# A change to a kernel

A Trainium2 kernel in Tile for eight cores. Each change is traced through the code before it is run; then its result is given, and at the end why.

## The inputs

From the reference program:

~~~python
kernel_name = 'mk_perceiver_d1_seqx_r2_f9faf3'
~~~

The reference program's inputs, by name, type and shape, before any split over the cores:

~~~text
x: bfloat16 [16, 64, 512]
ctx_1024: bfloat16 [16, 512, 512]
L0_xattn_Wq: bfloat16 [512, 1024]
L0_xattn_bq: bfloat16 [1024]
L0_xattn_Wk: bfloat16 [512, 1024]
L0_xattn_bk: bfloat16 [1024]
L0_xattn_Wv: bfloat16 [512, 1024]
L0_xattn_bv: bfloat16 [1024]
L0_xattn_Wo: bfloat16 [1024, 512]
L0_xattn_bo: bfloat16 [512]
L0_xattn_ln_gamma: bfloat16 [512]
L0_xattn_ln_beta: bfloat16 [512]
L0_attn_Wq: bfloat16 [512, 512]
L0_attn_bq: bfloat16 [512]
L0_attn_Wk: bfloat16 [512, 512]
L0_attn_bk: bfloat16 [512]
L0_attn_Wv: bfloat16 [512, 512]
L0_attn_bv: bfloat16 [512]
L0_attn_Wo: bfloat16 [512, 512]
L0_attn_bo: bfloat16 [512]
L0_ffn_W1: bfloat16 [8, 512, 2048]
L0_ffn_b1: bfloat16 [8, 2048]
L0_ffn_W2: bfloat16 [8, 2048, 512]
L0_ffn_b2: bfloat16 [8, 512]
L0_ffn_Wr: bfloat16 [512, 8]
L0_ffn_br: bfloat16 [8]
~~~

## The kernel

This version passes the check below. Parts that the changes do not touch are left out, as marked.

~~~python
import numpy as np
import concourse.bass as bass
import concourse.tile as tile
from concourse import mybir
from concourse.libnrt import (
    PhysicalAddress,
    get_dma_mask_from_physical,
    logical_to_physical_core_id,
)
BF = mybir.dt.bfloat16
F32 = mybir.dt.float32
I32 = mybir.dt.int32
ACT = mybir.ActivationFunctionType
ALU = mybir.AluOpType
AX = mybir.AxisListType
ALL = ("core_a", "core_b", "hbm")
BIG = 4096.0
def input_shard_spec():
    return {
        "x": (ALL, None, None),
        "ctx_1024": (ALL, None, None),
        "L0_ffn_W1": (("core_a", "core_b"), None, None),
        "L0_ffn_b1": (("core_a", "core_b"), None),
        "L0_ffn_W2": (("core_a", "core_b"), None, None),
        "L0_ffn_b2": (("core_a", "core_b"), None),
    }
def _consts():
    import ml_dtypes
    ident = np.eye(128)
    tri = np.triu(np.ones((128, 128)), 1)
    ones = np.ones((128, 128))
    iota = np.tile(np.arange(128)[None, :], (128, 1))
    cb = np.concatenate([ident, tri, ones, iota], axis=1).astype(ml_dtypes.bfloat16)
# ... lines 34 to 44 left out
    cf = np.concatenate(
        [np.tile(a, (4, 1)) for a in (cos * s, sin * s, cos, sin)], axis=1
    ).astype(np.float32)
    return cb, cf
def _route(arm, targets):
    first = arm.logical - arm.logical % 8
    node4 = arm.node_id_4 & 1
# ... lines 52 to 67 left out
def kernel(tc, ins, outs):
# ... lines 69 to 71 left out
    cb_d = nc.inline_tensor(cb_np, name="cb_table")
    cf_d = nc.inline_tensor(cf_np, name="cf_table")
    out = outs[0]
    ins = {k: v[tuple(slice(None) for _ in v.shape)] for k, v in ins.items()}
    out = out[tuple(slice(None) for _ in out.shape)]
    import contextlib
    with contextlib.ExitStack() as st:
        const = st.enter_context(tc.tile_pool(name="const", bufs=1))
        wpool = st.enter_context(tc.tile_pool(name="wpool", bufs=1))
        keep = st.enter_context(tc.tile_pool(name="keep", bufs=1))
        small = st.enter_context(tc.tile_pool(name="small", bufs=4))
        xallf = keep.tile([128, 4, 264], F32, name="xallf")
        xall = xallf[:, :, 0:256].bitcast(BF)
        prt = keep.tile([128, 4, 512], BF, name="prt")
        fin = keep.tile([128, 8, 512], BF, name="fin")
        nc.gpsimd.memset(fin[:], 0.0)
        cc = st.enter_context(
            tc.collective(replica_groups=groups, shared_outs=[xallf[:], prt[:], fin[:]], sems=3)
        )
        cb = const.tile([128, 512], BF, name="cb")
        cf = const.tile([128, 256], F32, name="cf")
        nc.scalar.dma_start(out=cb[:], in_=cb_d[:, :])
        ident, tri, ones, iota = (cb[:, i * 128 : (i + 1) * 128] for i in range(4))
        xin = keep.tile([128, 512], BF, name="xin")
        nc.sync.dma_start(out=xin[:], in_=ins["x"].rearrange("b s d -> (b s) d"))
        ctxn = wpool.tile([128, 8, 512], BF, name="ctxn")
        ctx_v = ins["ctx_1024"].rearrange("b (r p) d -> p (b r) d", p=128)
        wkq = wpool.tile([128, 2, 4, 1024], BF, name="wkq", tag="wkq")
        wk = wkq[:, 0, :, :]
        wq = wkq[:, 1, :, :]
        wk_v = ins["L0_xattn_Wk"].rearrange("(k p) n -> p k n", p=128)
        nc.sync.dma_start(out=ctxn[:, 0:4, :], in_=ctx_v[:, 0:4, :])
        nc.sync.dma_start(out=wk[:, :, 0:512], in_=wk_v[:, :, 0:512])
        brow = const.tile([128, 128], BF, name="brow")
        nc.gpsimd.memset(brow[:], 0.0)
        boff = 0
        bpos = {}
        for nm, rows in (
            ("L0_xattn_bq", 8),
# ... lines 111 to 113 left out
        ):
            nc.scalar.dma_start(
                out=brow[boff : boff + rows, :], in_=ins[nm].rearrange("(r f) -> r f", f=128)
            )
            bpos[nm] = boff
            boff += rows
        bpos["b1"] = boff
        nc.scalar.dma_start(
            out=brow[boff : boff + 32, :],
            in_=ins["L0_ffn_b1"].rearrange("e (r f) -> (e r) f", f=128),
        )
        nc.sync.dma_start(out=ctxn[:, 4:8, :], in_=ctx_v[:, 4:8, :])
        nc.sync.dma_start(out=wk[:, :, 512:1024], in_=wk_v[:, :, 512:1024])
        nc.sync.dma_start(out=wq, in_=ins["L0_xattn_Wq"].rearrange("(k p) n -> p k n", p=128))
        wv = wpool.tile([128, 4, 1024], BF, name="wv")
        nc.sync.dma_start(out=wv[:], in_=ins["L0_xattn_Wv"].rearrange("(k p) n -> p k n", p=128))
        wo = wpool.tile([128, 8, 512], BF, name="wo")
        nc.sync.dma_start(out=wo[:], in_=ins["L0_xattn_Wo"].rearrange("(k p) n -> p k n", p=128))
        def bcast(nm, ap):
            t = const.tile([128, 512], BF, name=nm)
            nc.scalar.dma_start(out=t[:], in_=ap.unsqueeze(0).to_broadcast([128, 512]))
            return t
        bo_b = bcast("bo_b", ins["L0_xattn_bo"])
        ga_b = bcast("ga_b", ins["L0_xattn_ln_gamma"])
        be_b = bcast("be_b", ins["L0_xattn_ln_beta"])
        abo_b = bcast("abo_b", ins["L0_attn_bo"])
        b2_b = [bcast(f"b2_b{e}", ins["L0_ffn_b2"][e, :]) for e in range(2)]
        nc.scalar.dma_start(out=cf[:], in_=cf_d[:, :])
        aw = {}
        for nm in ("Wq", "Wk", "Wv", "Wo"):
            t = wpool.tile([128, 4, 512], BF, name="a" + nm)
            nc.sync.dma_start(
                out=t[:], in_=ins["L0_attn_" + nm].rearrange("(k p) n -> p k n", p=128)
            )
            aw[nm] = t
        abr = const.tile([1, 2, 2, 512], BF, name="abr")
        nc.scalar.dma_start(out=abr[:, 0, 0, :], in_=ins["L0_attn_bq"].unsqueeze(0))
        nc.scalar.dma_start(out=abr[:, 1, 0, :], in_=ins["L0_attn_bk"].unsqueeze(0))
        wr = const.tile([128, 4, 8], BF, name="wr")
        nc.scalar.dma_start(out=wr[:], in_=ins["L0_ffn_Wr"].rearrange("(k p) n -> p k n", p=128))
        brr = const.tile([1, 8], BF, name="brr")
        nc.scalar.dma_start(out=brr[:], in_=ins["L0_ffn_br"].unsqueeze(0))
        w1 = []
        w2 = []
        def load_w1(e):
            t = wpool.tile([128, 4, 2048], BF, name=f"w1_{e}")
            w1.append(t)
            v = ins["L0_ffn_W1"][e, :, :].rearrange("(k p) n -> p k n", p=128)
            nc.sync.dma_start(out=t[:], in_=v)
        def load_w2(e, tag):
            t = wpool.tile([128, 16, 512], BF, name=f"w2_{e}", tag=tag)
            w2.append(t)
            v = ins["L0_ffn_W2"][e, :, :].rearrange("(k p) n -> p k n", p=128)
            nc.sync.dma_start(out=t[:], in_=v)
        load_w1(0)
        load_w2(0, "w2a")
        load_w1(1)
        asw = {}
        for i, nm in enumerate(("Wq", "Wk")):
            t = wpool.tile([128, 4, 512], BF, name="s" + nm)
            src = aw[nm][:].rearrange("p k (c two) -> p (k c) two", two=2)
            dst = t[:].rearrange("p k (c two) -> p (k c) two", two=2)
            nc.gpsimd.tensor_copy(out=dst[:, :, 0], in_=src[:, :, 1])
            nc.gpsimd.tensor_copy(out=dst[:, :, 1], in_=src[:, :, 0])
            asw[nm] = t
            src = abr[:, i, 0, :].rearrange("p (c two) -> p c two", two=2)
            dst = abr[:, i, 1, :].rearrange("p (c two) -> p c two", two=2)
            nc.gpsimd.tensor_copy(out=dst[:, :, 0], in_=src[:, :, 1])
            nc.gpsimd.tensor_copy(out=dst[:, :, 1], in_=src[:, :, 0])
        mhalf = const.tile([128, 1], F32, name="mhalf")
        nc.gpsimd.memset(mhalf[:], -0.5)
        def ln_stats(src):
            stt = small.tile([128, 6], F32, name="stt")
            nc.vector.bn_stats(out=stt[:], in_=src)
            mv = small.tile([128, 2], F32, name="mv")
            nc.vector.bn_aggr(out=mv[:], in_=stt[:])
            rstd = small.tile([128, 1], F32, name="rstd")
            nc.vector.tensor_scalar_add(out=rstd[:], in0=mv[:, 1:2], scalar1=1e-5)
            nc.gpsimd.tensor_tensor(out=rstd[:], in0=rstd[:], in1=mhalf[:], op=ALU.pow)
            return mv, rstd
        def normalize(dst, src, mv, rstd):
            nc.vector.tensor_scalar(
                out=dst, in0=src, scalar1=mv[:, 0:1], scalar2=rstd[:],
                op0=ALU.subtract, op1=ALU.mult,
            )
        x1 = keep.tile([128, 512], F32, name="x1")
        with (
            tc.tile_pool(name="xa", bufs=1) as xa,
            tc.tile_pool(name="xw", bufs=3) as xw,
            tc.tile_pool(name="pp", bufs=3, space=bass.MemoryType.PSUM) as pp,
            tc.tile_pool(name="pt", bufs=2, space=bass.MemoryType.PSUM) as ptp,
            tc.tile_pool(name="ps", bufs=2, space=bass.MemoryType.PSUM) as psp,
            tc.tile_pool(name="po", bufs=1, space=bass.MemoryType.PSUM) as pop,
        ):
            bt_ps = ptp.tile([128, 128], BF, name="bt_ps", tag="tr")
            nc.tensor.transpose(bt_ps[:], brow[:], ident)
            bt = const.tile([128, 128], F32, name="bt")
            nc.vector.tensor_copy(out=bt[:], in_=bt_ps[:])
            bq8 = const.tile([128, 8], F32, name="bq8")
            nc.vector.tensor_scalar_mul(bq8[:], bt[:, 0:8], 0.125)
            mv, rstd = ln_stats(xin[:])
            xn = xa.tile([128, 512], F32, name="xn")
            normalize(xn[:], xin[:], mv, rstd)
            xnb = xa.tile([128, 512], BF, name="xnb")
            nc.vector.tensor_copy(out=xnb[:], in_=xn[:])
            xnT = xa.tile([128, 4, 128], BF, name="xnT")
            tp = ptp.tile([128, 4, 128], BF, name="tp", tag="tr")
            for k in range(4):
                nc.tensor.transpose(tp[:, k, :], xnb[:, k * 128 : (k + 1) * 128], ident)
            nc.vector.tensor_scalar_mul(out=xnT[:], in0=tp[:], scalar1=0.125)
            ctxT = xa.tile([128, 4, 1024], BF, name="ctxT")
            for r in range(8):
                tp = ptp.tile([128, 4, 128], BF, name="tp", tag="tr")
                for k in range(4):
                    nc.tensor.transpose(tp[:, k, :], ctxn[:, r, k * 128 : (k + 1) * 128], ident)
                (nc.vector.tensor_copy if r % 2 else nc.scalar.copy)(
                    out=ctxT[:, :, r * 128 : (r + 1) * 128], in_=tp[:]
                )
            qbd = xa.tile([128, 8, 2, 128], BF, name="qbd")
            nc.gpsimd.memset(qbd[:], 0.0)
            for jj in range(2):
                qp = pp.tile([128, 4, 2, 64], F32, name="qp", tag="big")
# ... lines 236 to 244 left out
                for h in range(2):
                    pr = slice(64 * h, 64 * h + 64)
                    nc.vector.tensor_tensor(
                        out=qbd[pr, jj * 4 : jj * 4 + 4, :, 64 * h : 64 * h + 64],
                        in0=qp[pr, :, :, :],
                        in1=bq8[pr, jj * 4 : jj * 4 + 4].unsqueeze(2).unsqueeze(3).to_broadcast([64, 4, 2, 64]),
                        op=ALU.add,
                    )
            V = xa.tile([128, 8, 1024], BF, name="V")
            oT = xa.tile([128, 8, 128], BF, name="oT")
            ev = 0
            for b in range(2):
                for r in range(4):
                    rr = b * 4 + r
                    for hf in range(2):
                        vp = pp.tile([128, 512], F32, name="vp", tag="big")
                        for k in range(4):
                            nc.tensor.matmul(
                                vp[:],
                                lhsT=ctxT[:, k, rr * 128 : (rr + 1) * 128],
                                rhs=wv[:, k, hf * 512 : (hf + 1) * 512],
                                start=k == 0,
                                stop=k == 3,
                            )
                        (nc.vector.tensor_copy if ev % 2 else nc.scalar.copy)(
                            out=V[:, rr, hf * 512 : (hf + 1) * 512], in_=vp[:]
                        )
                        ev += 1
                for j in range(8):
                    kp = pp.tile([128, 512], F32, name="kp", tag="big")
                    for k in range(4):
                        nc.tensor.matmul(
                            kp[:],
                            lhsT=wk[:, k, j * 128 : (j + 1) * 128],
                            rhs=ctxT[:, k, b * 512 : (b + 1) * 512],
                            start=k == 0,
                            stop=k == 3,
                        )
                    kc = xw.tile([128, 512], BF, name="kc")
                    bkc = bt[:, bpos["L0_xattn_bk"] + j : bpos["L0_xattn_bk"] + j + 1]
                    if ev % 2:
                        nc.vector.tensor_scalar_add(out=kc[:], in0=kp[:], scalar1=bkc)
                    else:
                        nc.scalar.activation(out=kc[:], in_=kp[:], func=ACT.Identity, bias=bkc)
                    ev += 1
                    sp = psp.tile([128, 512], F32, name="sp", tag="s")
                    nc.tensor.matmul(sp[:], lhsT=qbd[:, j, b, :], rhs=kc[:], start=True, stop=True)
                    nmax = small.tile([128, 1], F32, name="nmax")
                    nc.vector.tensor_reduce(
                        out=nmax[:], in_=sp[:], axis=AX.X, op=ALU.max, negate=True
                    )
                    P = xw.tile([128, 512], BF, name="P")
                    rs = small.tile([128, 1], F32, name="rs")
                    nc.scalar.activation(
                        out=P[:], in_=sp[:], func=ACT.Exp, bias=nmax[:], accum_out=rs[:]
                    )
                    ri = small.tile([128, 1], F32, name="ri")
                    nc.vector.reciprocal(out=ri[:], in_=rs[:])
                    dg = xw.tile([128, 128], BF, name="dg")
                    nc.vector.tensor_scalar_mul(out=dg[:], in0=ident, scalar1=ri[:])
                    pt = psp.tile([128, 4, 128], F32, name="ptt", tag="s")
                    for kt in range(4):
                        nc.tensor.matmul(
                            pt[:, kt, :],
                            lhsT=P[:, kt * 128 : (kt + 1) * 128],
                            rhs=dg[:],
                            start=True,
                            stop=True,
                        )
                    PT = xw.tile([128, 4, 128], BF, name="PT")
                    (nc.vector.tensor_copy if ev % 2 else nc.scalar.copy)(out=PT[:], in_=pt[:])
                    op_ = pop.tile([128, 128], F32, name="op_", tag="o")
                    for kt in range(4):
                        nc.tensor.matmul(
                            op_[:],
                            lhsT=V[:, b * 4 + kt, j * 128 : (j + 1) * 128],
                            rhs=PT[:, kt, :],
                            start=kt == 0,
                            stop=kt == 3,
                        )
                    for h in range(2):
                        pr = slice(64 * h, 64 * h + 64)
                        c0 = bpos["L0_xattn_bv"] + j
                        nc.vector.tensor_scalar_add(
                            out=oT[pr, j, b * 64 : b * 64 + 64],
                            in0=op_[pr, 64 * h : 64 * h + 64],
                            scalar1=bt[pr, c0 : c0 + 1],
                        )
            yp = pp.tile([128, 512], F32, name="yp", tag="big")
            for j in range(8):
                nc.tensor.matmul(yp[:], lhsT=oT[:, j, :], rhs=wo[:, j, :], start=j == 0, stop=j == 7)
            res = xa.tile([128, 512], F32, name="res")
            nc.gpsimd.tensor_add(out=res[:], in0=xn[:], in1=bo_b[:])
            nc.vector.tensor_add(out=res[:], in0=res[:], in1=yp[:])
            mv, rstd = ln_stats(res[:])
            normalize(res[:], res[:], mv, rstd)
            xb = xa.tile([128, 512], F32, name="xb")
            nc.gpsimd.tensor_add(out=xb[:], in0=xin[:], in1=be_b[:])
            nc.vector.tensor_mul(out=res[:], in0=res[:], in1=ga_b[:])
            nc.vector.tensor_add(out=x1[:], in0=res[:], in1=xb[:])
        load_w2(1, "wkq")
        x2 = keep.tile([128, 512], F32, name="x2")
        with (
            tc.tile_pool(name="sa", bufs=1) as sa,
            tc.tile_pool(name="qps", bufs=4, space=bass.MemoryType.PSUM) as qps,
            tc.tile_pool(name="sps", bufs=1, space=bass.MemoryType.PSUM) as sps,
            tc.tile_pool(name="tps", bufs=2, space=bass.MemoryType.PSUM) as tps,
        ):
            mv, rstd = ln_stats(x1[:])
            xnb = sa.tile([128, 512], BF, name="xnb2")
            normalize(xnb[:], x1[:], mv, rstd)
            nc.gpsimd.tensor_add(out=x1[:], in0=x1[:], in1=abo_b[:])
            xnT = sa.tile([128, 4, 192], BF, name="xnT2")
            tp = tps.tile([128, 4, 128], BF, name="tp2", tag="t")
# ... lines 359 to 362 left out
            qb2 = sa.tile([128, 4, 4, 128], BF, name="qb2")
            nc.gpsimd.memset(qb2[:], 0.0)
            k2 = sa.tile([128, 4, 128], BF, name="k2")
            for i, nm in enumerate(("Wq", "Wk")):
                pss = []
                for sw, W in ((0, aw[nm]), (1, asw[nm])):
                    ps = qps.tile([128, 4, 128], F32, name="qk_ps", tag="q")
                    for j in range(4):
# ... lines 371 to 378 left out
                        nc.tensor.matmul(
                            ps[:, j, :],
                            lhsT=abr[:, i, sw, j * 128 : (j + 1) * 128],
                            rhs=ones[0:1, :],
                            start=False,
                            stop=True,
# ... lines 385 to 387 left out
                for sw in range(2):
                    t = sa.tile([128, 4, 2, 64], BF, name=f"rt{i}{sw}")
# ... lines 390 to 411 left out
            vbd = sa.tile([128, 2, 8, 64], BF, name="vbd")
            nc.gpsimd.memset(vbd[:], 0.0)
            for sw in range(2):
                vp = qps.tile([128, 512], F32, name="v2p", tag="q")
# ... lines 416 to 429 left out
            S = sps.tile([128, 16, 64], F32, name="S2")
# ... lines 431 to 439 left out
            mx = small.tile([128, 16], F32, name="mx")
            P2f = sa.tile([128, 16, 64], F32, name="P2f")
            P2 = sa.tile([128, 16, 64], BF, name="P2")
            sm = small.tile([128, 16], F32, name="sm")
# ... lines 444 to 461 left out
            pt2 = sa.tile([128, 8, 128], BF, name="pt2")
            for g in range(2):
                tp = tps.tile([128, 4, 128], BF, name="tp3", tag="t")
# ... lines 465 to 473 left out
            cps = qps.tile([128, 4, 128], F32, name="cps", tag="q")
# ... lines 475 to 483 left out
            cT = sa.tile([128, 4, 128], BF, name="cT")
# ... lines 485 to 491 left out
            yp = qps.tile([128, 512], F32, name="yp2", tag="q")
            for j in range(4):
                nc.tensor.matmul(
                    yp[:], lhsT=cT[:, j, :], rhs=aw["Wo"][:, j, :], start=j == 0, stop=j == 3
                )
            nc.vector.tensor_add(out=x2[:], in0=yp[:], in1=x1[:])
            mv, rstd = ln_stats(x2[:])
            x3 = sa.tile([128, 512], F32, name="x3")
            normalize(x3[:], x2[:], mv, rstd)
            xsf = keep.tile([128, 264], F32, name="xsf")
            xs = xsf[:, 0:256].bitcast(BF)
            nc.scalar.copy(out=xs, in_=x3[:])
            xl = sa.tile([128, 512], BF, name="xl")
            nc.vector.tensor_sub(out=xl[:], in0=x3[:], in1=xs)
            xrT = sa.tile([128, 2, 4, 128], BF, name="xrT")
            for i, src in enumerate((xs, xl[:])):
                tp = tps.tile([128, 4, 128], BF, name="tp4", tag="t")
# ... lines 509 to 511 left out
            lp = qps.tile([128, 8], F32, name="lp", tag="q")
# ... lines 513 to 519 left out
            lg = small.tile([128, 8], F32, name="lg")
            nc.vector.tensor_copy(out=lg[:], in_=lp[:])
            t8 = small.tile([128, 8], F32, name="t8")
            nc.vector.max(out=t8[:], in_=lg[:])
            nm = small.tile([128, 1], F32, name="nm")
            nc.vector.tensor_scalar_mul(nm[:], t8[:, 0:1], -1.0)
            ex = small.tile([128, 8], F32, name="ex")
            nc.scalar.activation(out=ex[:], in_=lg[:], func=ACT.Exp, bias=nm[:])
            we = small.tile([128, 8], F32, name="we")
            wsum = small.tile([128, 1], F32, name="wsum")
# ... lines 530 to 533 left out
            wrc = small.tile([128, 1], F32, name="wrc")
# ... lines 535 to 538 left out
        late = st.enter_context(tc.tile_pool(name="late", bufs=1))
# ... lines 540 to 552 left out
        cc.wait_inc(cc.sems[0], 16, acquire=[xallf[:]])
        ps_ = late.tile([128, 4, 512], BF, name="ps_")
        with (
            tc.tile_pool(name="fm", bufs=1) as fm,
            tc.tile_pool(name="fw", bufs=2) as fw,
            tc.tile_pool(name="acc", bufs=1, space=bass.MemoryType.PSUM) as accp,
            tc.tile_pool(name="gp", bufs=1, space=bass.MemoryType.PSUM) as gp,
            tc.tile_pool(name="hp", bufs=2, space=bass.MemoryType.PSUM) as hpp,
            tc.tile_pool(name="yp", bufs=1, space=bass.MemoryType.PSUM) as ypp,
        ):
            pid = nc.vector.partition_id()
            wv_all = xallf[:, :, 256:264]
            wown = fm.tile([128, 2, 4], F32, name="wown")
# ... lines 566 to 569 left out
            m = fm.tile([128, 2, 5], BF, name="m")
            nc.vector.memset(m[:], 0.0)
            nc.vector.tensor_single_scalar(out=m[:, :, 0:4], in_=wown[:], scalar=0.0, op=ALU.is_gt)
            cum = fm.tile([128, 2, 5], BF, name="cum")
# ... lines 574 to 576 left out
            pp_ = gp.tile([128, 2, 5], F32, name="pp_", tag="g")
# ... lines 578 to 581 left out
            mb = fm.tile([128, 2, 4], F32, name="mb")
# ... lines 583 to 585 left out
            pos = fm.tile([128, 2, 4], F32, name="pos")
            nc.vector.tensor_tensor(out=pos[:], in0=pp_[:, :, 0:4], in1=mb[:], op=ALU.add)
            cnt = fm.tile([128, 2], I32, name="cnt")
# ... lines 589 to 603 left out
            acc = [accp.tile([128, 512], F32, name=f"acc{s}") for s in range(4)]
            def ffn_tile(e, t, first):
                if t:
                    pst = fw.tile([128, 4], F32, name="pst")
# ... lines 608 to 610 left out
                P = fw.tile([128, 4, 128], BF, name="Pg")
                Pw = fw.tile([128, 4, 128], BF, name="Pw")
# ... lines 613 to 621 left out
                g = gp.tile([128, 4, 128], F32, name="gx", tag="g")
# ... lines 623 to 628 left out
                xsel = fw.tile([128, 4, 128], BF, name="xsel")
                nc.vector.tensor_copy(out=xsel[:], in_=g[:])
                hT = fw.tile([128, 16, 128], BF, name="hT")
                for q in range(4):
                    hp_ = hpp.tile([128, 4, 128], F32, name="hp_")
# ... lines 634 to 644 left out
                ct_ps = gp.tile([128, 4, 128], BF, name="ct_ps", tag="g")
                for s in range(4):
                    nc.tensor.transpose(ct_ps[:, s, :], Pw[:, s, :], ident)
                ct = fw.tile([128, 4, 128], BF, name="ct")
                nc.vector.tensor_copy(out=ct[:], in_=ct_ps[:])
                y = ypp.tile([128, 512], F32, name="y")
# ... lines 651 to 654 left out
                yb = fw.tile([128, 512], BF, name="yb")
                nc.vector.tensor_add(out=yb[:], in0=y[:], in1=b2_b[e][:])
# ... lines 657 to 685 left out
        cc.wait_inc(cc.sems[1], 16, acquire=[prt[:]])
        fo = late.tile([128, 512], BF, name="fo")
        t0 = late.tile([128, 512], F32, name="t0")
        t1 = late.tile([128, 512], F32, name="t1")
# ... lines 690 to 693 left out
        for arm in tc.SwitchCoreId([mybir.EngineType.Pool]):
# ... lines 695 to 709 left out
            if me == 0:
                cc.wait_inc(cc.sems[2], 64, acquire=[fin[:]])
        nc.sync.dma_start(
            out=out.rearrange("(r b) s d -> (b s) r d", b=2), in_=fin[:]
        )
~~~

## The check

Each version is built for the chip and then run in the instruction-level simulator with its race detector on. The run must end, and the outputs must be finite and agree with the reference within bounds. A version can fail by a data race, a semaphore race, a deadlock, NaN or inf, wrong values, a read of memory that it has not written, or a refusal by the build. The simulator fills memory that was never written with NaN and refuses most reads of bytes that still belong to an earlier tile. Tile gives a tile its slot at its first write; tiles of one tag take their slots in the order in which the code first writes them, while other ready work may be reordered; a deadlock over slots is found when the kernel is built.

## Change 1, to the kernel above

~~~diff
--- before.py
+++ after.py
@@ -84,26 +84,31 @@
         xall = xallf[:, :, 0:256].bitcast(BF)
         prt = keep.tile([128, 4, 512], BF, name="prt")
         fin = keep.tile([128, 8, 512], BF, name="fin")
-        nc.gpsimd.memset(fin[:], 0.0)
+        nc.vector.memset(fin[:], 0.0)
         cc = st.enter_context(
             tc.collective(replica_groups=groups, shared_outs=[xallf[:], prt[:], fin[:]], sems=3)
         )
         cb = const.tile([128, 512], BF, name="cb")
         cf = const.tile([128, 256], F32, name="cf")
-        nc.scalar.dma_start(out=cb[:], in_=cb_d[:, :])
         ident, tri, ones, iota = (cb[:, i * 128 : (i + 1) * 128] for i in range(4))
         xin = keep.tile([128, 512], BF, name="xin")
-        nc.sync.dma_start(out=xin[:], in_=ins["x"].rearrange("b s d -> (b s) d"))
         ctxn = wpool.tile([128, 8, 512], BF, name="ctxn")
         ctx_v = ins["ctx_1024"].rearrange("b (r p) d -> p (b r) d", p=128)
         wkq = wpool.tile([128, 2, 4, 1024], BF, name="wkq", tag="wkq")
         wk = wkq[:, 0, :, :]
         wq = wkq[:, 1, :, :]
         wk_v = ins["L0_xattn_Wk"].rearrange("(k p) n -> p k n", p=128)
+        wq_v = ins["L0_xattn_Wq"].rearrange("(k p) n -> p k n", p=128)
+        nc.sync.dma_start(out=cb[:], in_=cb_d[:, :])
         nc.sync.dma_start(out=ctxn[:, 0:4, :], in_=ctx_v[:, 0:4, :])
+        nc.sync.dma_start(out=xin[:], in_=ins["x"].rearrange("b s d -> (b s) d"))
         nc.sync.dma_start(out=wk[:, :, 0:512], in_=wk_v[:, :, 0:512])
+        nc.sync.dma_start(out=wq[:, :, 0:512], in_=wq_v[:, :, 0:512])
+        nc.sync.dma_start(out=wk[:, :, 512:1024], in_=wk_v[:, :, 512:1024])
+        nc.sync.dma_start(out=wq[:, :, 512:1024], in_=wq_v[:, :, 512:1024])
+        nc.sync.dma_start(out=ctxn[:, 4:8, :], in_=ctx_v[:, 4:8, :])
         brow = const.tile([128, 128], BF, name="brow")
-        nc.gpsimd.memset(brow[:], 0.0)
+        nc.vector.memset(brow[:], 0.0)
         boff = 0
         bpos = {}
         for nm, rows in (
@@ -112,33 +117,33 @@
             ("L0_xattn_bv", 8),
             ("L0_attn_bv", 4),
         ):
-            nc.scalar.dma_start(
+            nc.gpsimd.dma_start(
                 out=brow[boff : boff + rows, :], in_=ins[nm].rearrange("(r f) -> r f", f=128)
             )
             bpos[nm] = boff
             boff += rows
         bpos["b1"] = boff
-        nc.scalar.dma_start(
+        nc.gpsimd.dma_start(
             out=brow[boff : boff + 32, :],
             in_=ins["L0_ffn_b1"].rearrange("e (r f) -> (e r) f", f=128),
         )
-        nc.sync.dma_start(out=ctxn[:, 4:8, :], in_=ctx_v[:, 4:8, :])
-        nc.sync.dma_start(out=wk[:, :, 512:1024], in_=wk_v[:, :, 512:1024])
-        nc.sync.dma_start(out=wq, in_=ins["L0_xattn_Wq"].rearrange("(k p) n -> p k n", p=128))
-        wv = wpool.tile([128, 4, 1024], BF, name="wv")
-        nc.sync.dma_start(out=wv[:], in_=ins["L0_xattn_Wv"].rearrange("(k p) n -> p k n", p=128))
-        wo = wpool.tile([128, 8, 512], BF, name="wo")
-        nc.sync.dma_start(out=wo[:], in_=ins["L0_xattn_Wo"].rearrange("(k p) n -> p k n", p=128))
-        def bcast(nm, ap):
-            t = const.tile([128, 512], BF, name=nm)
-            nc.scalar.dma_start(out=t[:], in_=ap.unsqueeze(0).to_broadcast([128, 512]))
-            return t
-        bo_b = bcast("bo_b", ins["L0_xattn_bo"])
-        ga_b = bcast("ga_b", ins["L0_xattn_ln_gamma"])
-        be_b = bcast("be_b", ins["L0_xattn_ln_beta"])
-        abo_b = bcast("abo_b", ins["L0_attn_bo"])
-        b2_b = [bcast(f"b2_b{e}", ins["L0_ffn_b2"][e, :]) for e in range(2)]
-        nc.scalar.dma_start(out=cf[:], in_=cf_d[:, :])
+        mhalf = const.tile([128, 1], F32, name="mhalf")
+        nc.vector.memset(mhalf[:], -0.5)
+        warm = const.tile([128, 1], F32, name="warm")
+        nc.scalar.activation(out=warm[:], in_=mhalf[:], func=ACT.Exp)
+        qbd = keep.tile([128, 8, 2, 128], BF, name="qbd")
+        nc.gpsimd.memset(qbd[:], 0.0)
+        wvo = wpool.tile([128, 8192], BF, name="wvo", tag="wvo")
+        wv = wvo[:, 0:4096].rearrange("p (k n) -> p k n", k=4)
+        wo = wvo[:, 4096:8192].rearrange("p (k n) -> p k n", k=8)
+        nc.sync.dma_start(out=wv, in_=ins["L0_xattn_Wv"].rearrange("(k p) n -> p k n", p=128))
+        nc.sync.dma_start(out=wo, in_=ins["L0_xattn_Wo"].rearrange("(k p) n -> p k n", p=128))
+        rowb = const.tile([1, 6, 512], BF, name="rowb")
+        for i, nm in enumerate(("L0_xattn_bo", "L0_attn_bo", "L0_attn_bq", "L0_attn_bk")):
+            nc.gpsimd.dma_start(out=rowb[:, i, :], in_=ins[nm].unsqueeze(0))
+        gb = const.tile([128, 2, 512], BF, name="gb")
+        for i, nm in enumerate(("L0_xattn_ln_gamma", "L0_xattn_ln_beta")):
+            nc.gpsimd.dma_start(out=gb[:, i, :], in_=ins[nm].unsqueeze(0).to_broadcast([128, 512]))
         aw = {}
         for nm in ("Wq", "Wk", "Wv", "Wo"):
             t = wpool.tile([128, 4, 512], BF, name="a" + nm)
@@ -146,17 +151,20 @@
                 out=t[:], in_=ins["L0_attn_" + nm].rearrange("(k p) n -> p k n", p=128)
             )
             aw[nm] = t
-        abr = const.tile([1, 2, 2, 512], BF, name="abr")
-        nc.scalar.dma_start(out=abr[:, 0, 0, :], in_=ins["L0_attn_bq"].unsqueeze(0))
-        nc.scalar.dma_start(out=abr[:, 1, 0, :], in_=ins["L0_attn_bk"].unsqueeze(0))
+        nc.sync.dma_start(out=cf[:], in_=cf_d[:, :])
         wr = const.tile([128, 4, 8], BF, name="wr")
-        nc.scalar.dma_start(out=wr[:], in_=ins["L0_ffn_Wr"].rearrange("(k p) n -> p k n", p=128))
+        nc.gpsimd.dma_start(out=wr[:], in_=ins["L0_ffn_Wr"].rearrange("(k p) n -> p k n", p=128))
         brr = const.tile([1, 8], BF, name="brr")
-        nc.scalar.dma_start(out=brr[:], in_=ins["L0_ffn_br"].unsqueeze(0))
+        nc.gpsimd.dma_start(out=brr[:], in_=ins["L0_ffn_br"].unsqueeze(0))
+        b2_b = const.tile([128, 2, 512], BF, name="b2_b")
+        nc.sync.dma_start(
+            out=b2_b[:].rearrange("p e d -> p (e d)"),
+            in_=ins["L0_ffn_b2"].rearrange("e d -> (e d)").unsqueeze(0).to_broadcast([128, 1024]),
+        )
         w1 = []
         w2 = []
-        def load_w1(e):
-            t = wpool.tile([128, 4, 2048], BF, name=f"w1_{e}")
+        def load_w1(e, tag):
+            t = wpool.tile([128, 4, 2048], BF, name=f"w1_{e}", tag=tag)
             w1.append(t)
             v = ins["L0_ffn_W1"][e, :, :].rearrange("(k p) n -> p k n", p=128)
             nc.sync.dma_start(out=t[:], in_=v)
@@ -165,9 +173,8 @@
             w2.append(t)
             v = ins["L0_ffn_W2"][e, :, :].rearrange("(k p) n -> p k n", p=128)
             nc.sync.dma_start(out=t[:], in_=v)
-        load_w1(0)
+        load_w1(0, "w1a")
         load_w2(0, "w2a")
-        load_w1(1)
         asw = {}
         for i, nm in enumerate(("Wq", "Wk")):
             t = wpool.tile([128, 4, 512], BF, name="s" + nm)
@@ -176,17 +183,16 @@
             nc.gpsimd.tensor_copy(out=dst[:, :, 0], in_=src[:, :, 1])
             nc.gpsimd.tensor_copy(out=dst[:, :, 1], in_=src[:, :, 0])
             asw[nm] = t
-            src = abr[:, i, 0, :].rearrange("p (c two) -> p c two", two=2)
-            dst = abr[:, i, 1, :].rearrange("p (c two) -> p c two", two=2)
+            src = rowb[:, 2 + i, :].rearrange("p (c two) -> p c two", two=2)
+            dst = rowb[:, 4 + i, :].rearrange("p (c two) -> p c two", two=2)
             nc.gpsimd.tensor_copy(out=dst[:, :, 0], in_=src[:, :, 1])
             nc.gpsimd.tensor_copy(out=dst[:, :, 1], in_=src[:, :, 0])
-        mhalf = const.tile([128, 1], F32, name="mhalf")
-        nc.gpsimd.memset(mhalf[:], -0.5)
-        def ln_stats(src):
-            stt = small.tile([128, 6], F32, name="stt")
-            nc.vector.bn_stats(out=stt[:], in_=src)
+        def ln_stats(chunks):
+            stt = small.tile([128, 2, 6], F32, name="stt")
+            for i, c in enumerate(chunks):
+                nc.vector.bn_stats(out=stt[:, i, :], in_=c)
             mv = small.tile([128, 2], F32, name="mv")
-            nc.vector.bn_aggr(out=mv[:], in_=stt[:])
+            nc.vector.bn_aggr(out=mv[:], in_=stt[:, 0 : len(chunks), :])
             rstd = small.tile([128, 1], F32, name="rstd")
             nc.vector.tensor_scalar_add(out=rstd[:], in0=mv[:, 1:2], scalar1=1e-5)
             nc.gpsimd.tensor_tensor(out=rstd[:], in0=rstd[:], in1=mhalf[:], op=ALU.pow)
@@ -199,39 +205,38 @@
         x1 = keep.tile([128, 512], F32, name="x1")
         with (
             tc.tile_pool(name="xa", bufs=1) as xa,
-            tc.tile_pool(name="xw", bufs=3) as xw,
+            tc.tile_pool(name="xw", bufs=4) as xw,
             tc.tile_pool(name="pp", bufs=3, space=bass.MemoryType.PSUM) as pp,
             tc.tile_pool(name="pt", bufs=2, space=bass.MemoryType.PSUM) as ptp,
-            tc.tile_pool(name="ps", bufs=2, space=bass.MemoryType.PSUM) as psp,
-            tc.tile_pool(name="po", bufs=1, space=bass.MemoryType.PSUM) as pop,
+            tc.tile_pool(name="ps", bufs=3, space=bass.MemoryType.PSUM) as psp,
         ):
+            ctxT = xa.tile([128, 4, 1024], BF, name="ctxT")
+            def ctx_transpose(r):
+                tp = ptp.tile([128, 4, 128], BF, name="tp", tag="tr")
+                for k in range(4):
+                    nc.tensor.transpose(tp[:, k, :], ctxn[:, r, k * 128 : (k + 1) * 128], ident)
+                (nc.vector.tensor_copy if r < 4 else nc.scalar.copy)(
+                    out=ctxT[:, :, r * 128 : (r + 1) * 128], in_=tp[:]
+                )
+            for r in range(4):
+                ctx_transpose(r)
+            mv, rstd = ln_stats([xin[:]])
+            xn = xa.tile([128, 512], F32, name="xn")
+            normalize(xn[:], xin[:], mv, rstd)
+            xnb = xa.tile([128, 512], BF, name="xnb")
+            nc.scalar.copy(out=xnb[:], in_=xn[:])
             bt_ps = ptp.tile([128, 128], BF, name="bt_ps", tag="tr")
             nc.tensor.transpose(bt_ps[:], brow[:], ident)
             bt = const.tile([128, 128], F32, name="bt")
             nc.vector.tensor_copy(out=bt[:], in_=bt_ps[:])
             bq8 = const.tile([128, 8], F32, name="bq8")
             nc.vector.tensor_scalar_mul(bq8[:], bt[:, 0:8], 0.125)
-            mv, rstd = ln_stats(xin[:])
-            xn = xa.tile([128, 512], F32, name="xn")
-            normalize(xn[:], xin[:], mv, rstd)
-            xnb = xa.tile([128, 512], BF, name="xnb")
-            nc.vector.tensor_copy(out=xnb[:], in_=xn[:])
             xnT = xa.tile([128, 4, 128], BF, name="xnT")
             tp = ptp.tile([128, 4, 128], BF, name="tp", tag="tr")
             for k in range(4):
                 nc.tensor.transpose(tp[:, k, :], xnb[:, k * 128 : (k + 1) * 128], ident)
             nc.vector.tensor_scalar_mul(out=xnT[:], in0=tp[:], scalar1=0.125)
-            ctxT = xa.tile([128, 4, 1024], BF, name="ctxT")
-            for r in range(8):
-                tp = ptp.tile([128, 4, 128], BF, name="tp", tag="tr")
-                for k in range(4):
-                    nc.tensor.transpose(tp[:, k, :], ctxn[:, r, k * 128 : (k + 1) * 128], ident)
-                (nc.vector.tensor_copy if r % 2 else nc.scalar.copy)(
-                    out=ctxT[:, :, r * 128 : (r + 1) * 128], in_=tp[:]
-                )
-            qbd = xa.tile([128, 8, 2, 128], BF, name="qbd")
-            nc.gpsimd.memset(qbd[:], 0.0)
-            for jj in range(2):
+            def q_proj(jj):
                 qp = pp.tile([128, 4, 2, 64], F32, name="qp", tag="big")
                 for j in range(4):
                     for k in range(4):
@@ -250,98 +255,122 @@
                         in1=bq8[pr, jj * 4 : jj * 4 + 4].unsqueeze(2).unsqueeze(3).to_broadcast([64, 4, 2, 64]),
                         op=ALU.add,
                     )
-            V = xa.tile([128, 8, 1024], BF, name="V")
+            PT = xa.tile([128, 2, 4, 1024], BF, name="PT")
+            pcT = xa.tile([128, 4, 8, 2, 2, 64], BF, name="pcT")
+            kcs = {}
+            Ps = {}
+            def k_proj(i):
+                b, j = divmod(i, 8)
+                kp = pp.tile([128, 512], F32, name="kp", tag="big")
+                for k in range(4):
+                    nc.tensor.matmul(
+                        kp[:],
+                        lhsT=wk[:, k, j * 128 : (j + 1) * 128],
+                        rhs=ctxT[:, k, b * 512 : (b + 1) * 512],
+                        start=k == 0,
+                        stop=k == 3,
+                    )
+                kc = xw.tile([128, 512], BF, name="kc")
+                c0 = bpos["L0_xattn_bk"] + j
+                nc.scalar.activation(
+                    out=kc[:], in_=kp[:], func=ACT.Identity, bias=bt[:, c0 : c0 + 1]
+                )
+                kcs[i] = kc
+            def scores(i):
+                b, j = divmod(i, 8)
+                sp = psp.tile([128, 512], F32, name="sp", tag="s")
+                nc.tensor.matmul(sp[:], lhsT=qbd[:, j, b, :], rhs=kcs.pop(i)[:], start=True, stop=True)
+                nmax = small.tile([128, 1], F32, name="nmax")
+                nc.vector.tensor_reduce(
+                    out=nmax[:], in_=sp[:], axis=AX.X, op=ALU.max, negate=True
+                )
+                P = xw.tile([128, 512], BF, name="P")
+                rs = small.tile([128, 1], F32, name="rs")
+                nc.scalar.activation(
+                    out=P[:], in_=sp[:], func=ACT.Exp, bias=nmax[:], accum_out=rs[:]
+                )
+                ri = small.tile([128, 1], F32, name="ri")
+                nc.vector.reciprocal(out=ri[:], in_=rs[:])
+                nc.vector.tensor_scalar_mul(out=P[:], in0=P[:], scalar1=ri[:])
+                Ps[i] = P
+            def p_transpose(i):
+                b, j = divmod(i, 8)
+                P = Ps.pop(i)
+                pt = ptp.tile([128, 4, 128], BF, name="ptt", tag="tr")
+                for kt in range(4):
+                    nc.tensor.transpose(pt[:, kt, :], P[:, kt * 128 : (kt + 1) * 128], ident)
+                nc.vector.tensor_copy(out=PT[:, b, :, j * 128 : (j + 1) * 128], in_=pt[:])
+            def p_ctx(b, hf, c):
+                pc = pp.tile([128, 512], F32, name="pc", tag="big")
+                for kt in range(4):
+                    nc.tensor.matmul(
+                        pc[:],
+                        lhsT=ctxn[:, b * 4 + kt, c * 128 : (c + 1) * 128],
+                        rhs=PT[:, b, kt, hf * 512 : (hf + 1) * 512],
+                        start=kt == 0,
+                        stop=kt == 3,
+                    )
+                (nc.vector.tensor_copy if c % 2 else nc.scalar.copy)(
+                    out=pcT[:, c, 4 * hf : 4 * hf + 4, :, b, :],
+                    in_=pc[:].rearrange("p (j h q) -> p j h q", j=4, h=2),
+                )
+            for i in range(20):
+                if i < 16:
+                    k_proj(i)
+                if i in (0, 3):
+                    q_proj(i // 3)
+                if 1 <= i < 5:
+                    ctx_transpose(3 + i)
+                if 1 <= i < 17:
+                    scores(i - 1)
+                if 3 <= i < 19:
+                    p_transpose(i - 3)
+                if i >= 16:
+                    for hf in range(2):
+                        p_ctx(0, hf, i - 16)
+            for hf in range(2):
+                for c in range(4):
+                    p_ctx(1, hf, c)
             oT = xa.tile([128, 8, 128], BF, name="oT")
-            ev = 0
-            for b in range(2):
-                for r in range(4):
-                    rr = b * 4 + r
-                    for hf in range(2):
-                        vp = pp.tile([128, 512], F32, name="vp", tag="big")
-                        for k in range(4):
+            c0 = bpos["L0_xattn_bv"]
+            for jj in range(2):
+                op_ = pp.tile([128, 4, 128], F32, name="op_", tag="big")
+                for j in range(4):
+                    for c in range(4):
+                        for h in range(2):
+                            n0 = (4 * jj + j) * 128 + 64 * h
                             nc.tensor.matmul(
-                                vp[:],
-                                lhsT=ctxT[:, k, rr * 128 : (rr + 1) * 128],
-                                rhs=wv[:, k, hf * 512 : (hf + 1) * 512],
-                                start=k == 0,
-                                stop=k == 3,
+                                op_[64 * h : 64 * h + 64, j, :],
+                                lhsT=wv[:, c, n0 : n0 + 64],
+                                rhs=pcT[:, c, 4 * jj + j, h, :, :],
+                                start=c == 0,
+                                stop=c == 3,
                             )
-                        (nc.vector.tensor_copy if ev % 2 else nc.scalar.copy)(
-                            out=V[:, rr, hf * 512 : (hf + 1) * 512], in_=vp[:]
-                        )
-                        ev += 1
+                nc.vector.tensor_tensor(
+                    out=oT[:, 4 * jj : 4 * jj + 4, :],
+                    in0=op_[:],
+                    in1=bt[:, c0 + 4 * jj : c0 + 4 * jj + 4].unsqueeze(2).to_broadcast([128, 4, 128]),
+                    op=ALU.add,
+                )
+            xb = xa.tile([128, 512], F32, name="xb")
+            nc.gpsimd.tensor_add(out=xb[:], in0=xin[:], in1=gb[:, 1, :])
+            res = xa.tile([128, 512], F32, name="res")
+            yp = pp.tile([128, 512], F32, name="yp", tag="big")
+            for hf in range(2):
+                cs = slice(256 * hf, 256 * hf + 256)
+                nc.tensor.matmul(yp[:, cs], lhsT=ones[0:1, :], rhs=rowb[:, 0, cs], start=True, stop=False)
                 for j in range(8):
-                    kp = pp.tile([128, 512], F32, name="kp", tag="big")
-                    for k in range(4):
-                        nc.tensor.matmul(
-                            kp[:],
-                            lhsT=wk[:, k, j * 128 : (j + 1) * 128],
-                            rhs=ctxT[:, k, b * 512 : (b + 1) * 512],
-                            start=k == 0,
-                            stop=k == 3,
-                        )
-                    kc = xw.tile([128, 512], BF, name="kc")
-                    bkc = bt[:, bpos["L0_xattn_bk"] + j : bpos["L0_xattn_bk"] + j + 1]
-                    if ev % 2:
-                        nc.vector.tensor_scalar_add(out=kc[:], in0=kp[:], scalar1=bkc)
-                    else:
-                        nc.scalar.activation(out=kc[:], in_=kp[:], func=ACT.Identity, bias=bkc)
-                    ev += 1
-                    sp = psp.tile([128, 512], F32, name="sp", tag="s")
-                    nc.tensor.matmul(sp[:], lhsT=qbd[:, j, b, :], rhs=kc[:], start=True, stop=True)
-                    nmax = small.tile([128, 1], F32, name="nmax")
-                    nc.vector.tensor_reduce(
-                        out=nmax[:], in_=sp[:], axis=AX.X, op=ALU.max, negate=True
-                    )
-                    P = xw.tile([128, 512], BF, name="P")
-                    rs = small.tile([128, 1], F32, name="rs")
-                    nc.scalar.activation(
-                        out=P[:], in_=sp[:], func=ACT.Exp, bias=nmax[:], accum_out=rs[:]
-                    )
-                    ri = small.tile([128, 1], F32, name="ri")
-                    nc.vector.reciprocal(out=ri[:], in_=rs[:])
-                    dg = xw.tile([128, 128], BF, name="dg")
-                    nc.vector.tensor_scalar_mul(out=dg[:], in0=ident, scalar1=ri[:])
-                    pt = psp.tile([128, 4, 128], F32, name="ptt", tag="s")
-                    for kt in range(4):
-                        nc.tensor.matmul(
-                            pt[:, kt, :],
-                            lhsT=P[:, kt * 128 : (kt + 1) * 128],
-                            rhs=dg[:],
-                            start=True,
-                            stop=True,
-                        )
-                    PT = xw.tile([128, 4, 128], BF, name="PT")
-                    (nc.vector.tensor_copy if ev % 2 else nc.scalar.copy)(out=PT[:], in_=pt[:])
-                    op_ = pop.tile([128, 128], F32, name="op_", tag="o")
-                    for kt in range(4):
-                        nc.tensor.matmul(
-                            op_[:],
-                            lhsT=V[:, b * 4 + kt, j * 128 : (j + 1) * 128],
-                            rhs=PT[:, kt, :],
-                            start=kt == 0,
-                            stop=kt == 3,
-                        )
-                    for h in range(2):
-                        pr = slice(64 * h, 64 * h + 64)
-                        c0 = bpos["L0_xattn_bv"] + j
-                        nc.vector.tensor_scalar_add(
-                            out=oT[pr, j, b * 64 : b * 64 + 64],
-                            in0=op_[pr, 64 * h : 64 * h + 64],
-                            scalar1=bt[pr, c0 : c0 + 1],
-                        )
-            yp = pp.tile([128, 512], F32, name="yp", tag="big")
-            for j in range(8):
-                nc.tensor.matmul(yp[:], lhsT=oT[:, j, :], rhs=wo[:, j, :], start=j == 0, stop=j == 7)
-            res = xa.tile([128, 512], F32, name="res")
-            nc.gpsimd.tensor_add(out=res[:], in0=xn[:], in1=bo_b[:])
-            nc.vector.tensor_add(out=res[:], in0=res[:], in1=yp[:])
-            mv, rstd = ln_stats(res[:])
-            normalize(res[:], res[:], mv, rstd)
-            xb = xa.tile([128, 512], F32, name="xb")
-            nc.gpsimd.tensor_add(out=xb[:], in0=xin[:], in1=be_b[:])
-            nc.vector.tensor_mul(out=res[:], in0=res[:], in1=ga_b[:])
-            nc.vector.tensor_add(out=x1[:], in0=res[:], in1=xb[:])
+                    nc.tensor.matmul(yp[:, cs], lhsT=oT[:, j, :], rhs=wo[:, j, cs], start=False, stop=j == 7)
+                nc.vector.tensor_add(out=res[:, cs], in0=xn[:, cs], in1=yp[:, cs])
+            mv, rstd = ln_stats([res[:, 0:256], res[:, 256:512]])
+            nc.vector.scalar_tensor_tensor(
+                out=res[:], in0=res[:], scalar=mv[:, 0:1], in1=gb[:, 0, :],
+                op0=ALU.subtract, op1=ALU.mult,
+            )
+            nc.vector.scalar_tensor_tensor(
+                out=x1[:], in0=res[:], scalar=rstd[:], in1=xb[:], op0=ALU.mult, op1=ALU.add
+            )
+        load_w1(1, "wvo")
         load_w2(1, "wkq")
         x2 = keep.tile([128, 512], F32, name="x2")
         with (
@@ -350,10 +379,9 @@
             tc.tile_pool(name="sps", bufs=1, space=bass.MemoryType.PSUM) as sps,
             tc.tile_pool(name="tps", bufs=2, space=bass.MemoryType.PSUM) as tps,
         ):
-            mv, rstd = ln_stats(x1[:])
+            mv, rstd = ln_stats([x1[:]])
             xnb = sa.tile([128, 512], BF, name="xnb2")
             normalize(xnb[:], x1[:], mv, rstd)
-            nc.gpsimd.tensor_add(out=x1[:], in0=x1[:], in1=abo_b[:])
             xnT = sa.tile([128, 4, 192], BF, name="xnT2")
             tp = tps.tile([128, 4, 128], BF, name="tp2", tag="t")
             for k in range(4):
@@ -378,7 +406,7 @@
                             )
                         nc.tensor.matmul(
                             ps[:, j, :],
-                            lhsT=abr[:, i, sw, j * 128 : (j + 1) * 128],
+                            lhsT=rowb[:, 2 + i + 2 * sw, j * 128 : (j + 1) * 128],
                             rhs=ones[0:1, :],
                             start=False,
                             stop=True,
@@ -490,12 +518,13 @@
                 op=ALU.add,
             )
             yp = qps.tile([128, 512], F32, name="yp2", tag="q")
+            nc.tensor.matmul(yp[:], lhsT=ones[0:1, :], rhs=rowb[:, 1, :], start=True, stop=False)
             for j in range(4):
                 nc.tensor.matmul(
-                    yp[:], lhsT=cT[:, j, :], rhs=aw["Wo"][:, j, :], start=j == 0, stop=j == 3
+                    yp[:], lhsT=cT[:, j, :], rhs=aw["Wo"][:, j, :], start=False, stop=j == 3
                 )
             nc.vector.tensor_add(out=x2[:], in0=yp[:], in1=x1[:])
-            mv, rstd = ln_stats(x2[:])
+            mv, rstd = ln_stats([x2[:]])
             x3 = sa.tile([128, 512], F32, name="x3")
             normalize(x3[:], x2[:], mv, rstd)
             xsf = keep.tile([128, 264], F32, name="xsf")
@@ -653,7 +682,7 @@
                         y[:], lhsT=hT[:, ht, :], rhs=w2[e][:, ht, :], start=ht == 0, stop=ht == 15
                     )
                 yb = fw.tile([128, 512], BF, name="yb")
-                nc.vector.tensor_add(out=yb[:], in0=y[:], in1=b2_b[e][:])
+                nc.vector.tensor_add(out=yb[:], in0=y[:], in1=b2_b[:, e, :])
                 for s in range(4):
                     nc.tensor.matmul(
                         acc[s][:], lhsT=ct[:, s, :], rhs=yb[:], start=first, stop=True,
~~~

### Trace

1. Inventory, in diff order.
 - Memsets of `fin` and `brow` go to `nc.vector`.
 - `cb`, `xin`, `ctxn`, and `wk`/`wq` halves are reordered on sync; bias rows move to gpsimd DMAs.
 - New `mhalf` position, `warm`, and `qbd` in `keep`.
 - `wv` and `wo` become views of `wvo` (tag "wvo"); `rowb`, `gb` and a single `b2_b` replace the bias tiles.
 - `load_w1` takes a tag; `ln_stats` takes chunks.
 - Cross attention becomes a 20-trip pipeline through `PT`, `pcT` and `op_`; pools are xw 4, pp 3, ptp 2, psp 3.
 - `yp` is done in halves with a bias row; the norm tail is fused.
 - `load_w1(1, "wvo")` comes late; `rowb` replaces `abr` and `abo_b`.

2. Memsets and loads. `fin` is zeroed before `tc.collective(... shared_outs=[..., fin[:]] ...)`, now by another engine. Could a peer's write meet the memset? Tile tracks `fin` and makes the semaphores. The send code is left out, so only the printed order is known: memset first, collective entry next. `brow` is zeroed on Vector, then filled by gpsimd DMAs; write-after-write on one tile is tracked. None of these DMAs transposes, accumulates or casts, so either queue kind is legal.

3. New names. `rowb` rows: 0 bo, 1 attn bo, 2 bq, 3 bk by DMA; 4 and 5 from `dst = rowb[:, 4 + i, :]`, swapped. The reader `2 + i + 2 * sw` gives 2, 4 for i=0 and 3, 5 for i=1, all written. `gb[:, 0]` is gamma and `gb[:, 1]` beta. `b2_b` is written flat as 1024 and read `b2_b[:, e, :]`, which matches e-major order. `warm` reads `mhalf`, written the line before; nobody reads `warm`.

4. Space. const loses 6144 (six broadcasts) + 4096 (`abr`) and gains 6144 + 2048 + 2048 plus `warm`: level. wpool loses 16384, since `w1_1` shares with `wvo`; both are 16384 bytes (8192 bf16). keep gains 4096. xa was 38912; now 2048+1024+1024+8192+16384+16384+2048+2048+2048 = 51200, so +12288. xw was 3 x 3328 = 9984, now 4 x 2048 = 8192. During cross attention the net is -1792 apart from a few small tiles, such as the larger `stt`, and later phases are lower still. PSUM: 3+2+3 = 8 banks, all of them.

5. Pipeline trips.
 - Before the loop, `ctx_transpose` 0..3 fills `ctxT` columns 0..511.
 - i=0: `k_proj(0)`, `q_proj(0)` fills `qbd` j 0..3 for both b.
 - i=1: `k_proj(1)`, `ctx_transpose(4)`, `scores(0)`.
 - i=3: `k_proj(3)`, `q_proj(1)`, `ctx_transpose(6)`, `scores(2)`, `p_transpose(0)`.
 - i=5: `scores(4)`, the first use of j=4, follows `q_proj(1)`.
 - i=8: `k_proj(8)` reads `ctxT` 512..1023, complete after `ctx_transpose(7)` at i=4.
 - i=16: `scores(15)`, `p_transpose(13)`, `p_ctx(0, hf, 0)`; batch 0 of `PT` ended with `p_transpose(7)` at i=10.
 - i=18: `p_transpose(15)`. i=19: `p_ctx(0, hf, 3)`.
 - Afterwards `p_ctx(1, hf, c)` reads a complete batch 1.
 `qbd`'s off-diagonal zeros come from the gpsimd memset, ordered by the tile before the Vector adds. Lines 236 to 244, the q matmuls, are left out.

6. Slots. `kc` lives from trip i to i+1: two of 4. `P` is born at i+1 and dies at i+3 after `scores(i+2)`: three of 4. Every "tr", "s" and "big" tile is filled and evacuated inside its own function, so no holder needs a later tile of its tag. Does a wait cycle exist through "wvo"? The last readers of `wv`/`wo` are the `op_` and `yp` matmuls, all coded before `load_w1(1, "wvo")`; nothing they need is loaded after it. Likewise "wkq" is last read by `k_proj`/`q_proj`. The list `w1` still gets index 0, then 1.

7. Algebra. `pc` = sum over keys of ctx[key, d] times PT[key, (j h q)], d chunk c. It goes to `pcT[:, c, 4hf:4hf+4, :, b, :]`, shape [128,4,2,64], equal to the rearranged source. Then `op_[64h.., j]` sums over c of `wv[:, c, n0:n0+64]` against [2,64] = b, q. Rows are 64h + dim, columns b*64+q: the old `oT` layout. `P` is normalised before transposing, so adding bv afterwards stays right. `bt[:, c0+4jj+j]` is per partition, as before. Element counts match (128 against 2x64, contiguous).

8. PSUM bits in `op_`. Do the interleaved starts wipe a partial sum? For fixed j the order is c=0 h=0, c=0 h=1, c=1 h=0, and so on. h=0 writes partitions 0-63, h=1 64-127. The Trainium skill's PSUM page makes `first_mm` clear one bank over only the quadrants written, so the two open groups are independent. The next j starts after c=3 closed both; its clear removes bits, not data. No partial is lost.

9. `yp` halves. The group for columns 0..255 opens with the K=1 bias, then j 0..7. The second half's `start=True` clears the bits of a finished half only. `nc.vector.tensor_add(out=res[:, cs], ...)` reads the bank while TensorE could write the other half: a collision by bank, were it unordered. Tile's bank tracker orders same-bank pairs of different engines within a tensor, which closes it. K=1 and K=128 share row group 0 and issue in order.

10. bf16 `ptt` transposes: input and output are bf16, each block is 128 contiguous columns, so pairs are aligned words. Vector reads bf16 from PSUM, which is legal.

11. Norm. `ln_stats([res[:, 0:256], res[:, 256:512]])` writes both stat rows and aggregates two equal chunks; single-chunk callers pass `stt[:, 0:1, :]`, so the unwritten row is not read. x1 = (res-mean)*gamma*rstd + xin + beta, as before. The second stage drops `abo_b` from `x1`; row 1 of `rowb` enters `yp2` with start=True and the j loop has start=False, so x2 is unchanged in value.

12. GpSimd touches only SBUF in the new lines. Scalar and Vector write `pcT` from PSUM with at most one PSUM input. In `scalar_tensor_tensor` all operands start at partition 0.

13. Weighing. No certain fault appeared. The riskiest new access is the interleaved accumulation in `op_`, closed by `op_[64 * h : 64 * h + 64, j, :]` keeping the groups in separate quadrants with j outermost. Remaining doubts are builder acceptance of the [2,64] moving operand and the memset of `fin` on Vector before the collective. A pass is expected.

Verdict before the run: it passes the check (chance of passing: 82 in 100).

### Result

The version passed the check.

## Why change 1 passed

A near version failed with a data race:

~~~text
concourse.bass_interp.WorkerRaceCondition: Worker process crashed during simulation: 1 (exit code 1)
Worker 1 raised bass_rust.RaceCondition: Multi-core race on fin_108: prior op issued by core 0, current op issued by core 1 (detected on core 0)
WRITE(fin_108) without proper synchronization with prior op WRITE(fin_108) which is core 0 Pool instruction #11, but this WRITE is only synchronized with core 0 Pool instructions through #4.
Prior Instruction I-138 :  PL Memset wait:S[DMAHOSTGEN0_88]>=16 out=[dt.bfloat16@fin_108_set:[[4096, 128], [1, 4096]]] mode=Const constant=0  layer=timed_kernel
[cut]
~~~

From that version to this one:

~~~diff
--- before.py
+++ after.py
@@ -85,4 +85,5 @@
         prt = keep.tile([128, 4, 512], BF, name="prt")
         fin = keep.tile([128, 8, 512], BF, name="fin")
+        nc.vector.memset(fin[:], 0.0)
         cc = st.enter_context(
             tc.collective(replica_groups=groups, shared_outs=[xallf[:], prt[:], fin[:]], sems=3)
@@ -133,5 +134,4 @@
         qbd = keep.tile([128, 8, 2, 128], BF, name="qbd")
         nc.gpsimd.memset(qbd[:], 0.0)
-        nc.gpsimd.memset(fin[:], 0.0)
         wvo = wpool.tile([128, 8192], BF, name="wvo", tag="wvo")
         wv = wvo[:, 0:4096].rearrange("p (k n) -> p k n", k=4)
~~~

The easiest break is the zeroing of `fin`, a buffer that peers write. Here `nc.vector.memset(fin[:], 0.0)` stands before `tc.collective(..., shared_outs=[xallf[:], prt[:], fin[:]], sems=3)`. The near version had `nc.gpsimd.memset(fin[:], 0.0)` after that entry, behind the `qbd` memset. Its message names core 1's WRITE on `fin_108` against core 0's Pool instruction #11, the memset I-138. Core 1's write was synchronised only through core 0's Pool #4.

The rule comes from the message and the two-hunk diff: a peer is ordered only after work that precedes this core's synchronisation with it, so a local initialisation of a shared output must precede that synchronisation, here the entry of the collective. That Pool #4 belongs to that entry is likely; the message does not name it. The engine is not the cause: the earlier passing kernel ran the memset on gpsimd, also before the entry. A later `cc.wait_inc(cc.sems[2], 64, acquire=[fin[:]])` could not help, since it orders only this core's later accesses.

The rebuilt attention also holds: `op_` keeps its two open groups on partitions 0-63 and 64-127, separate quadrants under the Trainium skill's PSUM page, and `load_w1(1, "wvo")` follows the last readers of `wv` and `wo`. No chip run is shown.

The trace in hindsight. Step 2 touched the deciding place: "memset first, collective entry next". It reasoned from local tile tracking, did not say why the entry orders a peer's write, and step 13 ranked `op_` as riskier, so the real risk was only partly closed.

One false detail, step 6: "Every "tr", "s" and "big" tile is filled and evacuated inside its own function". `bt_ps`, the `tp` feeding `xnT`, `op_` and `yp` lie in no helper function; each is evacuated inline before the next allocation of its tag, so the conclusion stands.

The space figures recount: -16384 + 4096 + 12288 - 1792 = -1792.

The result settles in the simulator both doubts of step 13: the [2,64] moving operand and the Vector memset. Step 5 left the q matmuls unseen; step 2 left the sends unseen.

To carry over. When initialisation of a collective's shared output is moved or changes engine, check that it still stands before the collective is entered; local tile tracking and a later `cc.wait_inc` do not order a peer's write after it.
